# A change to a kernel

A Trainium2 kernel in raw Bass for eight cores. Each change is traced through the code before it is run; then its result is given, and at the end why.

## The inputs

From the reference program:

~~~python
kernel_name = 'mk_dlrm_tower_d1_rec_r8_b6b7fd'
~~~

The reference program's inputs, by name, type and shape, before any split over the cores:

~~~text
dense_ctx: float32 [1024, 16]
ids: int32 [1024, 32]
tbl_0: float32 [1250, 16]
tbl_1: float32 [1000, 16]
tbl_2: float32 [1250, 16]
tbl_3: float32 [12500, 16]
tbl_4: float32 [12500, 16]
tbl_5: float32 [1250, 16]
tbl_6: float32 [12500, 16]
tbl_7: float32 [125000, 16]
tbl_8: float32 [1000, 16]
tbl_9: float32 [12500, 16]
tbl_10: float32 [1000, 16]
tbl_11: float32 [1000, 16]
tbl_12: float32 [12500, 16]
tbl_13: float32 [12500, 16]
tbl_14: float32 [12500, 16]
tbl_15: float32 [1250, 16]
tbl_16: float32 [125000, 16]
tbl_17: float32 [125000, 16]
tbl_18: float32 [12500, 16]
tbl_19: float32 [125000, 16]
tbl_20: float32 [12500, 16]
tbl_21: float32 [1250, 16]
tbl_22: float32 [1250, 16]
tbl_23: float32 [1250, 16]
tbl_24: float32 [1000, 16]
tbl_25: float32 [12500, 16]
tbl_26: float32 [1250, 16]
tbl_27: float32 [12500, 16]
tbl_28: float32 [125000, 16]
tbl_29: float32 [125000, 16]
tbl_30: float32 [125000, 16]
tbl_31: float32 [1250, 16]
W_top1: float32 [272, 512]
b_top1: float32 [512]
W_top2: float32 [512, 256]
b_top2: float32 [256]
W_top3: float32 [256, 1]
L0_rec_W0: float32 [128, 1024]
L0_rec_b0: float32 [128]
L0_rec_W1: float32 [128, 2048]
L0_rec_b1: float32 [128]
L0_rec_W2: float32 [128, 2048]
L0_rec_b2: float32 [128]
~~~

## The kernel

This version passes the check below.

~~~python
from contextlib import ExitStack
import concourse.bass as bass
from concourse import mybir
F32 = mybir.dt.float32
F32R = mybir.dt.float32r
I32 = mybir.dt.int32
ALU = mybir.AluOpType
ACT = mybir.ActivationFunctionType
AXIS = mybir.AxisListType
CORES = 8
FIELDS, EMB, P = 32, 16, 128
HALF = P // 2
BATCH = 1024
SAMPLES = BATCH // CORES
CHUNK_S = (16, 32, 32, 32, 16)
CHUNKS = len(CHUNK_S)
START = [sum(CHUNK_S[:c]) for c in range(CHUNKS)]
WIDTH = [s * EMB for s in CHUNK_S]
WIDE = max(WIDTH)
GROUPS = [P // s for s in CHUNK_S]
PER_GROUP = [FIELDS // g for g in GROUPS]
GATHER_AT = [sum(PER_GROUP[:c]) for c in range(CHUNKS + 1)]
GATHERS = GATHER_AT[-1]
NAMES = "ABCDE"
COPIES = P // FIELDS
PAIRS = FIELDS // 4
DENSE, TOP1, TOP2 = 16, 512, 256
MAIN = ("0A", "1A", "0B", "2A", "1B", "1C", "2B", "1D", "2C", "1E", "2D", "2E")
INSIDE = {"1B": "0C", "1C": "0D", "1D": "0E"}
LAST = MAIN[-1]
STEPS = tuple(s for m in MAIN for s in (m, INSIDE.get(m)) if s)
RELU_ORDER = tuple(s for m in MAIN for s in (INSIDE.get(m), m) if s)
Z_ORDER = (2, 0, 1, 3, 4, 5, 6, 7)
CUT = {"1B": 3, "1C": 5, "1D": 5}
class Share:
    def __init__(self, dve, pe, pool):
        self.dve, self.pe, self.pool = dve.split(), pe.split(), pool
        self.dve_lows = tuple(int(x[1:]) for x in self.dve if x[0] == "d")
        self.split = tuple(i for i in Z_ORDER if i in self.dve_lows + pool)
        self.native = tuple(i for i in Z_ORDER if i not in self.split)
    def lows_until(self, i):
        return sum(x[0] == "d" for x in self.dve[:self.dve.index(f"z{i}") + 2])
FIRST = Share("z2 z0 z1 z3 d1 z4 z5 z6 d5 z7 d6", "N2 H0 H1 H3 L1 N4 H5 H6 L0 N7 L5 L3 L6", (0, 3))
FIVE = Share("z2 z0 z1 z3 d1 z4 z5 z6 z7 d6", "N2 H0 H1 H3 L1 N4 L0 H5 H6 L3 N7 L6 L5", (0, 3, 5))
SIX = Share("z2 z0 z1 z3 d1 z4 z5 z6 z7 d6", "H2 H0 H1 H3 L2 L1 N4 L0 H5 H6 N7 L3 L6 L5", (2, 0, 3, 5))
SEVEN = Share("z2 z0 z1 z3 d1 z4 z5 z6 d4 z7 d6", "H2 H0 H1 H3 L2 L1 H4 L0 H5 H6 L4 N7 L3 L6 L5",
              (2, 0, 3, 5))
SIX_POOL = Share("z2 z0 z1 z3 d1 z4 z5 z6 z7", "H2 H0 H1 H3 L2 L1 N4 L0 H5 H6 N7 L3 L5 L6", (2, 0, 3, 5, 6))
SHARE = {"1A": FIRST, "2A": FIVE, "1B": SIX, "1C": SIX_POOL, "2B": SIX, "1D": SIX_POOL, "2C": SIX,
         "1E": FIVE, "2D": SIX, "2E": SEVEN}
SPLIT = tuple(i for i in range(PAIRS) if any(i in s.split for s in SHARE.values()))
NATIVE = tuple(i for i in range(PAIRS) if any(i in s.native for s in SHARE.values()))
RELU_AFTER = 3
Z_RING, S_RING, Y_BANKS = 8, 5, 3
WARM_GATHER, WARM_TURNED, WARM_SELECTED, WARM_FIRST, WARM_SECOND = 25, 4, 2, 6, 8
TURN = {"0A": 1, "1A": 2, "2A": 3, "1C": 4}
TURN_AFTER = {"1A": "L3", "2A": "H6", "1C": "H5"}
X4, ROT16, ROT = 0, 1, 2
SLOTS = 6
def layer(step):
    return int(step[0])
def chunk(step):
    return NAMES.index(step[1])
def in_order(layer0, rest, cut):
    items = []
    for s in MAIN:
        own = [(s, k) for k in (layer0 if layer(s) == 0 else rest(s))]
        n = cut(s) if s in INSIDE else len(own)
        items += own[:n] + [(INSIDE[s], k) for k in layer0 if s in INSIDE] + own[n:]
    return items
def tally(items):
    return {item: n + 1 for n, item in enumerate(items)}
RING = in_order((0, 1), lambda s: Z_ORDER, lambda s: Z_ORDER.index(CUT[s]) + 1)
S_ITEMS = in_order((), lambda s: SHARE[s].split, lambda s: 0)
Z = tally(in_order((0, "16", 1), lambda s: Z_ORDER, lambda s: Z_ORDER.index(CUT[s]) + 1))
PE = tally(in_order((0, 1, "16"), lambda s: SHARE[s].pe, lambda s: SHARE[s].pe.index(f"H{CUT[s]}") + 1))
HI = tally(in_order(("16",), lambda s: SHARE[s].split, lambda s: SHARE[s].split.index(CUT[s]) + 1))
LO_DVE = tally(in_order(("16",), lambda s: SHARE[s].dve_lows, lambda s: SHARE[s].lows_until(CUT[s])))
LO_POOL = tally(in_order((), lambda s: SHARE[s].pool, lambda s: 0))
H = tally([s for s in RELU_ORDER if layer(s) < 2])
Y = tally(RELU_ORDER)
def build(nc, ids_d, table_d, eye_d, ident_d, select_d, w0_d, w0m_d, w16_d, w16m_d, w_split_d, w_native_d, bias_d,
          dense_d, top_w1, top_b1, top_w2, top_b2, top_w3, out_d):
    with ExitStack() as ctx:
        def sb(name, shape, dt=F32):
            return ctx.enter_context(nc.sbuf_tensor(name, shape, dt))
        def ps(name, shape):
            return ctx.enter_context(nc.psum_tensor(name, shape, F32))
        def sem(name):
            return ctx.enter_context(nc.semaphore(name))
        NS, NN = len(SPLIT), len(NATIVE)
        ids = sb("ids", [P, 2, GATHERS], I32)
        rows = sb("rows", [P, GATHERS], I32)
        gathered = sb("gathered", [P, GATHERS, EMB])
        eye = sb("eye", [P, CHUNK_S[0] + GROUPS[0]])
        ident = sb("ident", [P, P])
        xt = sb("xt", [P, CHUNKS, P])
        x0 = sb("x0", [P, SLOTS, WIDE])
        xrep = [sb(f"xrep_{c}", [P, FIELDS // 2, WIDE]) for c in "ab"]
        z_ring = sb("z_ring", [P, Z_RING, 2 * WIDE])
        zhi = sb("zhi", [P, S_RING, 2 * WIDE], F32R)
        zlo = sb("zlo", [P, S_RING, 2 * WIDE], F32R)
        z16 = sb("z16", [96, WIDE])
        z16s = sb("z16s", [96, WIDE], F32R)
        w0 = sb("w0", [P, 4, P])
        w16 = sb("w16", [96, P])
        w16s = sb("w16s", [96, P], F32R)
        w_hi = sb("w_hi", [P, 2, 2 * NS, P], F32R)
        w_lo = sb("w_lo", [P, 2, 2 * NS, P], F32R)
        w_nat = sb("w_nat", [P, 2, 2 * NN, P])
        bias = sb("bias", [P, 3])
        kept = [sb(f"kept_{c}", [P, 2, WIDE]) for c in "ab"]
        zsum = sb("zsum", [P, 2, SAMPLES])
        t3 = sb("t3", [P, 2])
        tb1 = sb("tb1", [P, 4])
        tb2 = sb("tb2", [P, 2])
        a1 = sb("a1", [P, 4, SAMPLES])
        a2 = sb("a2", [P, 2, SAMPLES])
        y_out = sb("y_out", [1, SAMPLES])
        stage = 2 * NS * P
        unused = xrep[1][:, :, :].rearrange("p t n -> p (t n)")
        warm = z_ring[:, Z_RING - 1, 0:P]
        w_stage = [unused[:, 0:stage].rearrange("p (t o) -> p t o", o=P),
                   xrep[0][:, 0:NS, WIDTH[0]:WIDTH[0] + 2 * P]]
        w0m = unused[:, stage:stage + 4 * P].rearrange("p (j o) -> p j o", j=4)
        w16m = unused[0:96, stage + 4 * P:stage + 5 * P]
        n = stage + 5 * P
        select_stage = unused[0:FIELDS, n:n + SLOTS * P].rearrange("p (s o) -> p s o", o=P)
        n += SLOTS * P
        x = unused[0:FIELDS, n:n + WIDTH[0]]
        n += WIDTH[0]
        spread = unused[:, n:n + EMB * FIELDS].rearrange("p (e f) -> p e f", f=FIELDS)
        top = x0[:, :, :].rearrange("p s n -> p (s n)")
        n1, n2 = 2 * TOP1, 2 * TOP1 + 4 * TOP2
        t1 = top[:, 0:n1].rearrange("p (k n) -> p k n", k=2)
        t2 = top[:, n1:n2].rearrange("p (k n) -> p k n", k=4)
        td = top[0:DENSE, n2:n2 + TOP1]
        dense = top[0:DENSE, n2 + TOP1:n2 + TOP1 + SAMPLES]
        select = zhi[0:FIELDS, 0, 0:SLOTS * P].rearrange("p (s o) -> p s o", o=P)
        x_hi, x_lo = zhi[0:FIELDS, 1, 0:WIDTH[0]], zlo[0:FIELDS, 1, 0:WIDTH[0]]
        x_dram = [nc.dram_tensor(f"x_dram_{c}", [2 * FIELDS, WIDTH[c]], F32, kind="Internal").ap()
                  for c in range(CHUNKS)]
        y_all = ps("y", [P, Y_BANKS, WIDE])
        y = [y_all[:, n, :] for n in range(Y_BANKS)]
        h_all = ps("h", [P, 4, WIDE])
        h_bank = (0, 1, 2, 0, 1)
        h = [h_all[:, n, 0:w] for n, w in zip(h_bank, WIDTH)]
        spare = h_all[:, 3, :]
        turned = ps("turned", [P, WIDE])
        selected_pair = [y_all[:, 1:3, 0:WIDTH[0]], h_all[:, 2:4, 0:WIDTH[0]]]
        selected_slot = [bank[:, 0:WIDTH[0]] for bank in
                         (h_all[:, 0, :], h_all[:, 1, :], y[1], y[2], h_all[:, 2, :], spare)]
        def y_of(step):
            return y[STEPS.index(step) % Y_BANKS][:, 0:WIDTH[chunk(step)]]
        top1_bank = [spare, turned[:, :], h[2], y_of("1E")]
        top2_bank = [h[4], h[3]]
        top3_bank = y_of("2D")
        ids_in = sem("ids_in")
        w0_in = sem("w0_in")
        w16_in = sem("w16_in")
        bias_in = sem("bias_in")
        split_in = [sem(f"split_in_{n}") for n in (1, 2)]
        native_in = [sem(f"native_in_{n}") for n in (1, 2)]
        top_in = sem("top_in")
        rows_made = sem("rows_made")
        rows_in = [sem(f"rows_in_{c}") for c in NAMES.lower()]
        warm_ready = sem("warm_ready")
        select_ready = sem("select_ready")
        spread_ready = sem("spread_ready")
        turned_ready = sem("turned_ready")
        x_ready = sem("x_ready")
        x_hi_ready = sem("x_hi_ready")
        x_lo_ready = sem("x_lo_ready")
        selected = sem("selected")
        x4_ready = sem("x4_ready")
        xt_ready = sem("xt_ready")
        x_stored = sem("x_stored")
        x0_in = sem("x0_in")
        xrep_in = [[sem(f"xrep_in_{c}{q}") for q in range(4)] for c in "ab"]
        w0_ready = sem("w0_ready")
        whi_ready = sem("whi_ready")
        wlo_ready = sem("wlo_ready")
        z_ready = sem("z_ready")
        hi_ready = sem("hi_ready")
        lo_dve_ready = sem("lo_dve_ready")
        lo_pool_ready = sem("lo_pool_ready")
        pe_done = sem("pe_done")
        h_ready = sem("h_ready")
        y_read = sem("y_read")
        folded = sem("folded")
        sum_pool = sem("sum_pool")
        sum_dve = sem("sum_dve")
        top1_done = sem("top1_done")
        top2_done = sem("top2_done")
        top3_done = sem("top3_done")
        a1_act = sem("a1_act")
        a1_dve = sem("a1_dve")
        a2_act = sem("a2_act")
        a2_dve = sem("a2_dve")
        y_out_ready = sem("y_out_ready")
        out_stored = sem("out_stored")
        SUMS = [(s, layer(s) - 1) for s in STEPS if layer(s) and s != LAST]
        SUM = {s: n + 1 for n, (s, _) in enumerate(SUMS)}
        def z_pair_of(step, i):
            return z_ring[:, RING.index((step, i)) % Z_RING, 0:2 * WIDTH[chunk(step)]]
        def slot(step, i):
            return S_ITEMS.index((step, i)) % S_RING
        def hi_of(step, i):
            return zhi[:, slot(step, i), 0:2 * WIDTH[chunk(step)]]
        def lo_of(step, i):
            return zlo[:, slot(step, i), 0:2 * WIDTH[chunk(step)]]
        def before(items, item, n):
            at = items.index(item) - n
            return items[at] if at >= 0 else None
        def low_made(eng, step, i):
            if i in SHARE[step].pool:
                eng.wait_ge(lo_pool_ready, LO_POOL[step, i])
            else:
                eng.wait_ge(lo_dve_ready, LO_DVE[step, i])
        def low_slot_free(eng, step, i):
            old = before(S_ITEMS, (step, i), S_RING)
            if old:
                eng.wait_ge(pe_done, PE[old[0], f"L{old[1]}"])
        def as_staged(w, n):
            return w[:, n].rearrange("p (t k) o -> p t (k o)", k=2) if n else w[:, n]
        block = ctx.enter_context(nc.Block())
        @block.sync
        def _(sp):
            sp.dma_start(ids[...], ids_d).then_inc(ids_in, 16)
            for to, src in ((eye[...], eye_d), (w0[...], w0_d), (w0m, w0m_d)):
                sp.dma_start(to, src).then_inc(w0_in, 16)
            for to, src in ((w16[...], w16_d), (w16m, w16m_d), (select_stage, select_d)):
                sp.dma_start(to, src).then_inc(w16_in, 16)
            sp.dma_start(w_stage[0], w_split_d[:, 0]).then_inc(split_in[0], 16)
            for to, src in ((bias[...], bias_d), (ident[...], ident_d)):
                sp.dma_start(to, src).then_inc(bias_in, 16)
            sp.wait_ge(rows_in[0], 16 * PER_GROUP[0])
            sp.dma_start(w_stage[1], w_split_d[:, 1].rearrange("p (t k) o -> p t (k o)", k=2)
                         ).then_inc(split_in[1], 16)
            def x_rows(q, row, steps):
                return bass.AP(tensor=x_dram[q].tensor, offset=row * WIDTH[q],
                               ap=[[step * WIDTH[q], n] for step, n in steps] + [[1, WIDTH[q]]])
            def replicate(q, n):
                for j in range(2):
                    sp.dma_start(xrep[q % 2][HALF * j:HALF * (j + 1), 4 * n:4 * n + 4, 0:WIDTH[q]],
                                 x_rows(q, 8 * n + j, [(0, HALF), (2, 4)])
                                 ).then_inc(xrep_in[q % 2][n], 16)
            def fetch_first():
                sp.wait_ge(x_ready, 1)
                sp.dma_start(x_dram[0][0:FIELDS, :], x).then_inc(x_stored, 16)
                sp.dma_start(w_nat[:, 0], w_native_d[:, 0]).then_inc(native_in[0], 16)
                sp.wait_ge(x_stored, 16)
                for n in (1, 0):
                    replicate(0, n)
            def store(q):
                sp.wait_ge(xt_ready, q)
                for r in range(2):
                    sp.dma_start(bass.AP(tensor=x_dram[q].tensor, offset=r * FIELDS * WIDTH[q],
                                         ap=[[CHUNK_S[q], PER_GROUP[q] * EMB],
                                             [PER_GROUP[q] * WIDTH[q], GROUPS[q]], [1, CHUNK_S[q]]]),
                                 xt[0:PER_GROUP[q] * EMB, q, :].rearrange("p (j b) -> p j b", j=GROUPS[q])
                                 ).then_inc(x_stored, 16)
            def fetch_x0(q):
                sp.wait_ge(z_ready, Z["0" + NAMES[q - 1], 1])
                sp.wait_ge(x_stored, 16 + 32 * q)
                for r in range(COPIES):
                    part = slice(FIELDS * r, FIELDS * (r + 1))
                    sp.dma_start(x0[part, X4:ROT, 0:WIDTH[q]], x_rows(q, 0, [(1, FIELDS), (16, 2)])
                                 ).then_inc(x0_in, 16)
                    sp.dma_start(x0[part, ROT:SLOTS, 0:WIDTH[q]], x_rows(q, r, [(1, FIELDS), (4, 4)])
                                 ).then_inc(x0_in, 16)
            def fetch_xrep(q, quarters=(1, 0, 2, 3)):
                for n in quarters:
                    if q >= 2:
                        sp.wait_ge(z_ready, Z["2" + NAMES[q - 2], 2 * n + 1])
                    replicate(q, n)
            fetch_first()
            replicate(0, 2)
            store(1)
            replicate(0, 3)
            fetch_x0(1)
            sp.dma_start(w_nat[:, 1], w_native_d[:, 1]).then_inc(native_in[1], 16)
            sp.wait_ge(turned_ready, 1)
            sp.wait_ge(x_lo_ready, 1)
            sp.wait_ge(w0_ready, 2)
            sp.wait_ge(wlo_ready, 2)
            sp.wait_ge(select_ready, 1)
            replicate(1, 1)
            store(2)
            replicate(1, 0)
            fetch_x0(2)
            for n in (2, 3):
                replicate(1, n)
            sp.wait_ge(wlo_ready, 3)
            store(3)
            fetch_xrep(2, (1, 0, 2))
            fetch_x0(3)
            fetch_xrep(2, (3,))
            store(4)
            fetch_xrep(3, (1, 0))
            fetch_x0(4)
            fetch_xrep(3, (2, 3))
            sp.wait_ge(z_ready, Z["0" + NAMES[-1], 1])
            fetch_xrep(4)
            sp.dma_start(t1, top_w1[0:2 * P, :].rearrange("(k p) n -> p k n", p=P)
                         ).then_inc(top_in, 16)
            sp.dma_start(td, top_w1[2 * P:2 * P + DENSE, :]).then_inc(top_in, 16)
            sp.dma_start(t2, top_w2.rearrange("(k p) n -> p k n", p=P)).then_inc(top_in, 16)
            for to, src in ((dense, dense_d), (t3[...], top_w3), (tb1[...], top_b1), (tb2[...], top_b2)):
                sp.dma_start(to, src).then_inc(top_in, 16)
            sp.wait_ge(y_out_ready, 1)
            sp.dma_start(out_d.rearrange("n a -> a n"), y_out[...]).then_inc(out_stored, 16)
            sp.wait_ge(out_stored, 16)
        TOP_LOADS = 7
        @block.gpsimd
        def _(pool):
            def gather(first, last):
                for n in range(first, last):
                    q = max(c for c in range(CHUNKS) if GATHER_AT[c] <= n)
                    nc.gpsimd.indirect_dma_start(
                        out=gathered[:, n, :], out_offset=None, in_=table_d,
                        in_offset=bass.IndirectOffsetOnAxis(ap=rows[:, n:n + 1], axis=0),
                    ).then_inc(rows_in[q], 16)
            def low(step, i):
                pool.wait_ge(hi_ready, HI[step, i])
                low_slot_free(pool, step, i)
                nc.gpsimd.tensor_tensor(lo_of(step, i), z_pair_of(step, i),
                                        hi_of(step, i).bitcast(F32), ALU.subtract).then_inc(lo_pool_ready, 1)
            def sum_part(step):
                q, part = chunk(step), layer(step) - 1
                v = kept[q % 2][:, part, 0:WIDTH[q]]
                n0 = 3 * (SUM[step] - 1)
                pool.wait_ge(y_read, Y[step])
                width = WIDTH[q] // 2
                for n in range(3):
                    nc.gpsimd.tensor_tensor(v[:, 0:width], v[:, 0:width], v[:, width:2 * width],
                                            ALU.add).then_inc(folded, 1)
                    pool.wait_ge(folded, n0 + n + 1)
                    width //= 2
                nc.gpsimd.tensor_tensor(zsum[:, part, START[q]:START[q] + CHUNK_S[q]],
                                        v[:, 0:width], v[:, width:2 * width],
                                        ALU.add).then_inc(sum_pool, 1)
            GATHERS_FIRST = 20
            GATHERS_AFTER = {"1A": (0, 8), "2A": (0, 0, 4)}
            SUM_AT = {"2A": "1A", "1B": "2A", "1C": "1B", "2B": "1C", "1D": "2B", "2C": "1D", "1E": "2C",
                      "2D": "1E", "2E": "2D"}
            pool.wait_ge(ids_in, 16)
            nc.gpsimd.tensor_tensor(
                rows[...], ids[:, 0, :], ids[:, 1, :], ALU.add).then_inc(rows_made, 1)
            pool.wait_ge(rows_made, 1)
            gather(0, GATHERS_FIRST)
            gathers = GATHERS_FIRST
            for step in MAIN:
                for k, i in enumerate(SHARE[step].pool if layer(step) else ()):
                    low(step, i)
                    if step in GATHERS_AFTER:
                        gather(gathers, gathers + GATHERS_AFTER[step][k])
                        gathers += GATHERS_AFTER[step][k]
                    if i == RELU_AFTER and step in SUM_AT:
                        sum_part(SUM_AT[step])
            assert gathers == GATHERS
        @block.scalar
        def _(act):
            def copy(to, src):
                return nc.scalar.activation(to, src, ACT.Copy)
            def turn_out(q):
                act.wait_ge(turned_ready, q + 1)
                copy(xt[0:PER_GROUP[q] * EMB, q, :], turned[0:PER_GROUP[q] * EMB, 0:P]
                     ).then_inc(xt_ready, 1)
            def high(step, i):
                act.wait_ge(z_ready, Z[step, i])
                old = before(S_ITEMS, (step, i), S_RING)
                if old:
                    act.wait_ge(pe_done, PE[old[0], f"H{old[1]}"])
                    low_made(act, *old)
                copy(hi_of(step, i), z_pair_of(step, i)).then_inc(hi_ready, 1)
            def high16(step):
                act.wait_ge(z_ready, Z[step, "16"])
                if chunk(step):
                    act.wait_ge(pe_done, PE["0" + NAMES[chunk(step) - 1], "16"])
                w = WIDTH[chunk(step)]
                copy(z16s[:, 0:w], z16[:, 0:w]).then_inc(hi_ready, 1)
            up, down = slice(HALF, P), slice(0, HALF)
            def relu(step):
                n, c = layer(step), chunk(step)
                act.wait_ge(pe_done, PE[step, SHARE[step].pe[-1] if n else "16"])
                yy, v = y_of(step), kept[c % 2][:, :, 0:WIDTH[c]]
                if n == 2:
                    if c >= 2:
                        act.wait_ge(sum_pool, SUM["2" + NAMES[c - 2]])
                    nc.scalar.activation(v[:, 1, :], yy[:, :], ACT.Relu,
                                         bias=bias[:, 2:3]).then_inc(y_read, 1)
                    return
                on, off = (up, down) if n == 0 else (down, up)
                to = h[c]
                if n == 0 and h_bank[c] in h_bank[:c]:
                    act.wait_ge(z_ready, Z["2" + NAMES[h_bank.index(h_bank[c])], Z_ORDER[-1]])
                nc.scalar.activation(to[on, :], yy[on, :], ACT.Relu, bias=bias[on, n:n + 1])
                nc.scalar.activation(to[off, :], yy[on, :], ACT.Relu,
                                     bias=bias[on, n:n + 1]).then_inc(h_ready, 1)
                if c >= 2 and n == 0:
                    act.wait_ge(sum_pool, SUM["1" + NAMES[c - 2]])
                nc.scalar.activation(v[off, 0, :], yy[off, :], ACT.Relu,
                                     bias=bias[off, n:n + 1]).then_inc(y_read, 1)
            act.wait_ge(w16_in, 48)
            copy(select, select_stage).then_inc(select_ready, 1)
            act.wait_ge(w0_ready, 2)
            copy(w16s[...], w16[...]).then_inc(whi_ready, 1)
            act.wait_ge(split_in[0], 16)
            copy(as_staged(w_hi, 0), w_stage[0]).then_inc(whi_ready, 1)
            act.wait_ge(turned_ready, 1)
            copy(x, turned[0:FIELDS, 0:WIDTH[0]]).then_inc(x_ready, 1)
            act.wait_ge(x_ready, 1)
            copy(x_hi, x).then_inc(x_hi_ready, 1)
            act.wait_ge(selected, X4 + 1)
            copy(x0[:, X4, 0:WIDTH[0]], selected_slot[X4]).then_inc(x4_ready, 1)
            act.wait_ge(bias_in, 32)
            high16("0A")
            act.wait_ge(split_in[1], 16)
            copy(as_staged(w_hi, 1), w_stage[1]).then_inc(whi_ready, 1)
            relu("0A")
            turn_out(TURN["0A"])
            for step, last in zip(MAIN[1:], MAIN):
                if layer(step) == 0:
                    if step in TURN:
                        turn_out(TURN[step])
                    high16(step)
                    relu(last)
                    continue
                for i in SHARE[step].split:
                    high(step, i)
                    if i == RELU_AFTER and last != "0A":
                        relu(last)
                    if step in INSIDE and i == CUT[step]:
                        high16(INSIDE[step])
                if step in TURN:
                    turn_out(TURN[step])
                if step in INSIDE:
                    relu(INSIDE[step])
            relu(LAST)
            act.wait_ge(top_in, 16 * TOP_LOADS)
            for m in (0, 2):
                act.wait_ge(top1_done, m + 1)
                nc.scalar.activation(a1[:, m, :], top1_bank[m][:, 0:SAMPLES], ACT.Relu,
                                     bias=tb1[:, m:m + 1]).then_inc(a1_act, 1)
            act.wait_ge(top2_done, 1)
            nc.scalar.activation(a2[:, 0, :], top2_bank[0][:, 0:SAMPLES], ACT.Relu,
                                 bias=tb2[:, 0:1]).then_inc(a2_act, 1)
        @block.vector
        def _(dve):
            def slot_free(step, i):
                old = before(RING, (step, i), Z_RING)
                if not old:
                    return
                s, n = old
                if layer(s) == 0:
                    dve.wait_ge(pe_done, PE[s, n])
                elif n in SHARE[s].native:
                    dve.wait_ge(pe_done, PE[s, f"N{n}"])
                else:
                    low_made(dve, s, n)
            def z_pair(step, i):
                c, n = chunk(step), layer(step)
                if i == Z_ORDER[0]:
                    dve.wait_ge(h_ready, H[f"{n - 1}{step[1]}"])
                if n == 1:
                    dve.wait_ge(xrep_in[c % 2][i // 2], 32 * (c // 2 + 1))
                slot_free(step, i)
                nc.vector.tensor_tensor(
                    z_pair_of(step, i).rearrange("p (t n) -> p t n", t=2),
                    xrep[c % 2][:, 2 * i:2 * i + 2, 0:WIDTH[c]],
                    h[c][:, None, :].to_broadcast([P, 2, WIDTH[c]]), ALU.mult).then_inc(z_ready, 1)
            def low(step, i):
                dve.wait_ge(hi_ready, HI[step, i])
                low_slot_free(dve, step, i)
                nc.vector.tensor_tensor(lo_of(step, i), z_pair_of(step, i),
                                        hi_of(step, i).bitcast(F32), ALU.subtract).then_inc(lo_dve_ready, 1)
            def layer0(step):
                c = chunk(step)
                w = WIDTH[c]
                x4 = x0[:, X4:X4 + 1, 0:w]
                shifted16 = x0[0:96, ROT16, 0:w]
                shifted = [x0[:, n:n + 2, 0:w] for n in (ROT, ROT + 2)]
                if c:
                    dve.wait_ge(x0_in, 16 * 2 * COPIES * c)
                else:
                    shifted16, shifted = selected_slot[ROT16][0:96, :], selected_pair
                    dve.wait_ge(x4_ready, 1)
                def pair(i):
                    if c == 0:
                        dve.wait_ge(selected, 3 * i + 3)
                    slot_free(step, i)
                    nc.vector.tensor_tensor(
                        z_pair_of(step, i).rearrange("p (t n) -> p t n", t=2), shifted[i],
                        x4.to_broadcast([P, 2, w]), ALU.mult).then_inc(z_ready, 1)
                pair(0)
                if c == 0:
                    dve.wait_ge(selected, 4)
                else:
                    dve.wait_ge(lo_dve_ready, LO_DVE["0" + NAMES[c - 1], "16"])
                nc.vector.tensor_tensor(z16[:, 0:w], shifted16, x0[0:96, X4, 0:w], ALU.mult
                                        ).then_inc(z_ready, 1)
                pair(1)
            def low16(step):
                dve.wait_ge(hi_ready, HI[step, "16"])
                mid, w = slice(FIELDS, HALF), WIDTH[chunk(step)]
                nc.vector.tensor_tensor(z16s[mid, 0:w], z16[mid, 0:w], z16s[mid, 0:w].bitcast(F32),
                                        ALU.subtract).then_inc(lo_dve_ready, 1)
            def w_low(n):
                nc.vector.tensor_tensor(as_staged(w_lo, n), w_stage[n], as_staged(w_hi, n).bitcast(F32),
                                        ALU.subtract).then_inc(wlo_ready, 1)
            nc.vector.memset(warm, 0.0).then_inc(warm_ready, 1)
            dve.wait_ge(w0_in, 3 * 16)
            nc.vector.tensor_tensor(w0[...], w0[...], w0m, ALU.add).then_inc(w0_ready, 1)
            dve.wait_ge(w16_in, 3 * 16)
            nc.vector.tensor_tensor(w16[...], w16[...], w16m, ALU.add).then_inc(w0_ready, 1)
            dve.wait_ge(whi_ready, 1)
            dve.wait_ge(w0_ready, 2)
            third = slice(HALF, 96)
            nc.vector.tensor_tensor(w16s[third, :], w16[third, :], w16s[third, :].bitcast(F32),
                                    ALU.subtract).then_inc(wlo_ready, 1)
            dve.wait_ge(rows_in[0], 16 * PER_GROUP[0])
            j, k = GROUPS[0], PER_GROUP[0]
            nc.vector.tensor_tensor(
                spread.rearrange("p e (j k) -> p e j k", j=j),
                gathered[:, 0:k, :].rearrange("p k e -> p e k")[:, :, None, :].to_broadcast([P, EMB, j, k]),
                eye[:, None, CHUNK_S[0]:, None].to_broadcast([P, EMB, j, k]), ALU.mult
            ).then_inc(spread_ready, 1)
            dve.wait_ge(x_hi_ready, 1)
            nc.vector.tensor_tensor(x_lo, x, x_hi.bitcast(F32), ALU.subtract).then_inc(x_lo_ready, 1)
            layer0("0A")
            low16("0A")
            dve.wait_ge(whi_ready, 2)
            w_low(0)
            for step in MAIN[1:]:
                if layer(step) == 0:
                    if step == "0B":
                        dve.wait_ge(whi_ready, 3)
                        w_low(1)
                    layer0(step)
                    low16(step)
                    continue
                for item, earlier in zip(SHARE[step].dve, (None,) + tuple(SHARE[step].dve)):
                    (z_pair if item[0] == "z" else low)(step, int(item[1:]))
                    if step in INSIDE:
                        if item == f"z{CUT[step]}":
                            layer0(INSIDE[step])
                        if earlier == f"z{CUT[step]}":
                            low16(INSIDE[step])
            dve.wait_ge(y_read, Y[LAST])
            q = CHUNKS - 1
            nc.vector.tensor_reduce(zsum[:, 1, START[q]:START[q] + CHUNK_S[q]],
                                    kept[q % 2][:, 1, 0:WIDTH[q]].rearrange("p (e b) -> p b e", e=EMB),
                                    AXIS.X, ALU.add).then_inc(sum_dve, 1)
            dve.wait_ge(top_in, 16 * TOP_LOADS)
            for m in (1, 3):
                dve.wait_ge(top1_done, m + 1)
                nc.vector.tensor_scalar(a1[:, m, :], top1_bank[m][:, 0:SAMPLES], tb1[:, m:m + 1], 0.0,
                                        ALU.add, ALU.max).then_inc(a1_dve, 1)
            dve.wait_ge(top2_done, 2)
            nc.vector.tensor_scalar(a2[:, 1, :], top2_bank[1][:, 0:SAMPLES], tb2[:, 1:2], 0.0,
                                    ALU.add, ALU.max).then_inc(a2_dve, 1)
            dve.wait_ge(top3_done, 1)
            nc.vector.tensor_copy(y_out[...], top3_bank[0:1, 0:SAMPLES]).then_inc(y_out_ready, 1)
        @block.tensor
        def _(pe):
            def turn_first():
                pe.wait_ge(spread_ready, 1)
                for e in range(EMB):
                    op = nc.tensor.matmul(turned[0:FIELDS, e * CHUNK_S[0]:(e + 1) * CHUNK_S[0]],
                                          spread[:, e, :], eye[:, 0:CHUNK_S[0]], start=True, stop=True)
                op.then_inc(turned_ready, 1)
            def select_x():
                pe.wait_ge(x_hi_ready, 1)
                for slots in (X4, ROT, ROT + 1), (ROT16, ROT + 2, ROT + 3):
                    for n in slots:
                        nc.tensor.matmul(selected_slot[n], select[:, n, :], x_hi,
                                         start=True, stop=False)
                    pe.wait_ge(x_lo_ready, 1)
                    for n in slots:
                        nc.tensor.matmul(selected_slot[n], select[:, n, :], x_lo,
                                         start=False, stop=True).then_inc(selected, 1)
            def keep_warm(n, bank=y[0], operand=warm):
                for _ in range(n):
                    nc.tensor.matmul(bank[:, 0:P], operand, operand, start=True, stop=True)
            def turn(q):
                if q > 1:
                    pe.wait_ge(xt_ready, q - 1)
                else:
                    pe.wait_ge(x_ready, 1)
                pe.wait_ge(rows_in[q], 16 * PER_GROUP[q])
                nc.tensor.matmul(turned[0:PER_GROUP[q] * EMB, 0:P],
                                 gathered[:, GATHER_AT[q]:GATHER_AT[q + 1], :].rearrange("p k e -> p (k e)"),
                                 ident[:, :], start=True, stop=True, is_transpose=True
                                 ).then_inc(turned_ready, 1)
            def y_free(step):
                old = before(STEPS, step, Y_BANKS)
                if old:
                    pe.wait_ge(y_read, Y[old])
            def layer0(step):
                y_free(step)
                yy, width = y_of(step), WIDTH[chunk(step)]
                for i in range(2):
                    pe.wait_ge(z_ready, Z[step, i])
                    for k in range(2):
                        op = nc.tensor.matmul(yy, w0[:, 2 * i + k, :],
                                              z_pair_of(step, i)[:, k * width:(k + 1) * width],
                                              start=(i == 0 and k == 0), stop=False)
                    op.then_inc(pe_done, 1)
                pe.wait_ge(lo_dve_ready, LO_DVE[step, "16"])
                nc.tensor.matmul(yy, w16s[:, :], z16s[:, 0:width], start=False, stop=True).then_inc(pe_done, 1)
            def item_of(step, item):
                kind, i = item[0], int(item[1:])
                n, width = layer(step) - 1, WIDTH[chunk(step)]
                first, final = item == SHARE[step].pe[0], item == SHARE[step].pe[-1]
                if kind == "N":
                    pe.wait_ge(z_ready, Z[step, i])
                    at = NATIVE.index(i)
                    terms = [(w_nat[:, n, 2 * at + k, :], z_pair_of(step, i), k) for k in range(2)]
                else:
                    at = SPLIT.index(i)
                    if kind == "H":
                        pe.wait_ge(hi_ready, HI[step, i])
                        terms = [(w[:, n, 2 * at + k, :], hi_of(step, i), k)
                                 for k in range(2) for w in (w_hi, w_lo)]
                    else:
                        low_made(pe, step, i)
                        terms = [(w_hi[:, n, 2 * at + k, :], lo_of(step, i), k) for k in range(2)]
                for t, (w, z, k) in enumerate(terms):
                    op = nc.tensor.matmul(y_of(step), w, z[:, k * width:(k + 1) * width],
                                          start=(first and t == 0),
                                          stop=(final and t == len(terms) - 1))
                op.then_inc(pe_done, 1)
            pe.wait_ge(warm_ready, 1)
            keep_warm(WARM_GATHER)
            pe.wait_ge(w0_in, 3 * 16)
            turn_first()
            pe.wait_ge(select_ready, 1)
            keep_warm(WARM_TURNED)
            select_x()
            keep_warm(WARM_SELECTED)
            pe.wait_ge(w0_ready, 2)
            pe.wait_ge(wlo_ready, 1)
            layer0("0A")
            pe.wait_ge(bias_in, 32)
            keep_warm(WARM_FIRST, y[1], ident[:, :])
            turn(TURN["0A"])
            pe.wait_ge(native_in[0], 16)
            pe.wait_ge(wlo_ready, 2)
            for step in MAIN[1:]:
                if layer(step) == 0:
                    keep_warm(WARM_SECOND, y_of(step), ident[:, :])
                    layer0(step)
                    continue
                y_free(step)
                if step == "2A":
                    pe.wait_ge(native_in[1], 16)
                    pe.wait_ge(wlo_ready, 3)
                if step == LAST:
                    pe.wait_ge(top_in, 16 * TOP_LOADS)
                    pe.wait_ge(sum_pool, SUM["1E"])
                    pe.wait_ge(xt_ready, CHUNKS - 1)
                    pe.wait_ge(z_ready, Z["2C", Z_ORDER[-1]])
                    for m in range(4):
                        out = slice(m * P, (m + 1) * P)
                        if m == 3:
                            pe.wait_ge(y_read, Y["1E"])
                        nc.tensor.matmul(top1_bank[m][:, 0:SAMPLES], t1[:, 0, out], zsum[:, 0, :],
                                         start=True, stop=False)
                        nc.tensor.matmul(top1_bank[m][:, 0:SAMPLES], td[:, out], dense,
                                         start=False, stop=False)
                for item in SHARE[step].pe:
                    item_of(step, item)
                    if step in TURN and item == TURN_AFTER[step]:
                        turn(TURN[step])
                    if step in INSIDE and item == f"H{CUT[step]}":
                        layer0(INSIDE[step])
            pe.wait_ge(sum_pool, SUM["2D"])
            pe.wait_ge(sum_dve, 1)
            for m in range(4):
                nc.tensor.matmul(top1_bank[m][:, 0:SAMPLES], t1[:, 1, m * P:(m + 1) * P], zsum[:, 1, :],
                                 start=False, stop=True).then_inc(top1_done, 1)
            for m in range(2):
                for k in range(4):
                    if m == 0:
                        if k % 2 == 0:
                            pe.wait_ge(a1_act, k // 2 + 1)
                        else:
                            pe.wait_ge(a1_dve, k // 2 + 1)
                    op = nc.tensor.matmul(top2_bank[m][:, 0:SAMPLES], t2[:, k, m * P:(m + 1) * P],
                                          a1[:, k, :], start=(k == 0), stop=(k == 3))
                op.then_inc(top2_done, 1)
            for k in range(2):
                if k == 0:
                    pe.wait_ge(a2_act, 1)
                else:
                    pe.wait_ge(a2_dve, 1)
                op = nc.tensor.matmul(top3_bank[0:1, 0:SAMPLES], t3[:, k:k + 1], a2[:, k, :],
                                      start=(k == 0), stop=(k == 1))
            op.then_inc(top3_done, 1)
def kernel(**inputs):
    import numpy as np
    import concourse.bacc as bacc
    from concourse.bass_utils import run_bass_kernel_spmd
    a = {k: np.asarray(v) for k, v in inputs.items()}
    swap = np.r_[HALF:P, 0:HALF]
    g = np.arange(FIELDS)
    d = np.arange(16)
    w0 = a["L0_rec_W0"].reshape(P, FIELDS, FIELDS)
    near = (g[None, :] + d[:, None]) % FIELDS
    rows = np.broadcast_to(g[None, :], near.shape)
    tiles = lambda w: np.ascontiguousarray(
        w.reshape(P, 4, 4, FIELDS).transpose(2, 3, 1, 0).reshape(P, 4, P))
    mirror = w0[:, near, rows].copy()
    mirror[:, 0, :] = 0
    triple = np.zeros((2, 3, FIELDS, P), w0.dtype)
    low = np.arange(16)
    triple[0, :, :16, :] = w0[:, low, low + 16].T
    triple[1, :, :16, :] = w0[:, low + 16, low].T
    w12 = np.stack([a["L0_rec_W1"][swap], a["L0_rec_W2"]])
    w12 = w12.reshape(2, P, FIELDS // 2, P).transpose(3, 0, 2, 1)
    pick = lambda pairs: np.ascontiguousarray(w12[:, :, [2 * i + k for i in pairs for k in (0, 1)]])
    columns = lambda v: np.ascontiguousarray(v.reshape(-1, P).T)
    sizes = [a[f"tbl_{f}"].shape[0] for f in range(FIELDS)]
    first = np.array([sum(sizes[:f]) for f in range(FIELDS)], np.int32)
    def laid_out(values):
        return np.concatenate([
            values[START[q]:START[q] + CHUNK_S[q]].reshape(CHUNK_S[q], GROUPS[q], PER_GROUP[q])
            .transpose(1, 0, 2).reshape(P, PER_GROUP[q]) for q in range(CHUNKS)], axis=1)
    first = laid_out(np.broadcast_to(first, (SAMPLES, FIELDS)))
    ids = [np.stack([laid_out(v), first], axis=1) for v in a["ids"].reshape(CORES, SAMPLES, FIELDS)]
    part = np.arange(P)
    takes = [part, part + 16] + [part + part // FIELDS + 4 * j for j in range(4)]
    select = np.zeros((FIELDS, SLOTS, P), np.float32)
    select[np.stack(takes) % FIELDS, np.arange(SLOTS)[:, None], part[None, :]] = 1
    shared = {
        "table": np.concatenate([a[f"tbl_{f}"] for f in range(FIELDS)]),
        "eye": np.concatenate([np.tile(np.eye(CHUNK_S[0], dtype=np.float32), (GROUPS[0], 1)),
                               np.repeat(np.eye(GROUPS[0], dtype=np.float32), CHUNK_S[0], axis=0)], axis=1),
        "ident": np.eye(P, dtype=np.float32), "select": select,
        "w0": tiles(w0[:, rows, near]), "w0m": tiles(mirror),
        "w16": triple[0].reshape(96, P), "w16m": triple[1].reshape(96, P),
        "w_split": pick(SPLIT), "w_native": pick(NATIVE),
        "bias": np.ascontiguousarray(np.stack([a["L0_rec_b0"], a["L0_rec_b1"][swap],
                                               a["L0_rec_b2"]], axis=1)),
        "top_w1": a["W_top1"], "top_b1": columns(a["b_top1"]), "top_w2": a["W_top2"],
        "top_b2": columns(a["b_top2"]), "top_w3": columns(a["W_top3"]),
    }
    cores = [{"ids": ids[c],
              "dense": np.ascontiguousarray(a["dense_ctx"][c * SAMPLES:(c + 1) * SAMPLES].T),
              **shared} for c in range(CORES)]
    nc = bacc.Bacc("TRN2", target_bir_lowering=False, num_devices=1)
    ap = {k: nc.dram_tensor(f"in_{k}", v.shape, mybir.dt.from_np(v.dtype), kind="ExternalInput").ap()
          for k, v in cores[0].items()}
    out = nc.dram_tensor("out_y", (SAMPLES, 1), F32, kind="ExternalOutput").ap()
    build(nc, ap["ids"], ap["table"], ap["eye"], ap["ident"],
          ap["select"], ap["w0"], ap["w0m"], ap["w16"], ap["w16m"],
          ap["w_split"], ap["w_native"], ap["bias"], ap["dense"], ap["top_w1"], ap["top_b1"],
          ap["top_w2"], ap["top_b2"], ap["top_w3"], out)
    got = run_bass_kernel_spmd(nc, [{f"in_{k}": v for k, v in core.items()} for core in cores],
                               core_ids=list(range(CORES)))
    return np.concatenate([got.results[c]["out_y"] for c in range(CORES)])
~~~

## The check

Each version is built for the chip and then run in the instruction-level simulator with its race detector on. The run must end, and the outputs must be finite and agree with the reference within bounds. A version can fail by a data race, a semaphore race, a deadlock, NaN or inf, wrong values, a read of memory that it has not written, or a refusal by the build. The simulator fills memory that was never written with NaN and refuses most reads of bytes that still belong to an earlier tile.

## Change 1, to the kernel above

~~~diff
--- before.py
+++ after.py
@@ -23,6 +23,9 @@
 GATHERS = GATHER_AT[-1]
 NAMES = "ABCDE"
 COPIES = P // FIELDS
+PARITY_COPIES = 8
+XREP_AT = (FIELDS // 2 * WIDE // 2, 0, 0, 0, 0)
+XREP_FREE = {2: (None, None, 3, 7), 3: (1, 3, 5, 7), 4: (1, 1, 3, 3)}
 PAIRS = FIELDS // 4
 DENSE, TOP1, TOP2 = 16, 512, 256
 MAIN = ("0A", "1A", "0B", "2A", "1B", "1C", "2B", "1D", "2C", "1E", "2D", "2E")
@@ -55,6 +58,7 @@
 WARM_GATHER, WARM_TURNED, WARM_SELECTED, WARM_FIRST, WARM_SECOND = 25, 4, 2, 6, 8
 TURN = {"0A": 1, "1A": 2, "2A": 3, "1C": 4}
 TURN_AFTER = {"1A": "L3", "2A": "H6", "1C": "H5"}
+COPY_AT = {"1A": (1, 1), "2A": (2, 3), "1B": (3, 3), "2B": (4, 3)}
 X4, ROT16, ROT = 0, 1, 2
 SLOTS = 6
 def layer(step):
@@ -96,7 +100,7 @@
         ident = sb("ident", [P, P])
         xt = sb("xt", [P, CHUNKS, P])
         x0 = sb("x0", [P, SLOTS, WIDE])
-        xrep = [sb(f"xrep_{c}", [P, FIELDS // 2, WIDE]) for c in "ab"]
+        xrep = [sb(f"xrep_{c}", [P, FIELDS // 2 * WIDE]) for c in "ab"]
         z_ring = sb("z_ring", [P, Z_RING, 2 * WIDE])
         zhi = sb("zhi", [P, S_RING, 2 * WIDE], F32R)
         zlo = sb("zlo", [P, S_RING, 2 * WIDE], F32R)
@@ -118,10 +122,10 @@
         a2 = sb("a2", [P, 2, SAMPLES])
         y_out = sb("y_out", [1, SAMPLES])
         stage = 2 * NS * P
-        unused = xrep[1][:, :, :].rearrange("p t n -> p (t n)")
+        unused = xrep[1]
         warm = z_ring[:, Z_RING - 1, 0:P]
         w_stage = [unused[:, 0:stage].rearrange("p (t o) -> p t o", o=P),
-                   xrep[0][:, 0:NS, WIDTH[0]:WIDTH[0] + 2 * P]]
+                   xrep[0][:, 0:stage].rearrange("p (t o) -> p t o", o=P)]
         w0m = unused[:, stage:stage + 4 * P].rearrange("p (j o) -> p j o", j=4)
         w16m = unused[0:96, stage + 4 * P:stage + 5 * P]
         n = stage + 5 * P
@@ -140,6 +144,8 @@
         x_hi, x_lo = zhi[0:FIELDS, 1, 0:WIDTH[0]], zlo[0:FIELDS, 1, 0:WIDTH[0]]
         x_dram = [nc.dram_tensor(f"x_dram_{c}", [2 * FIELDS, WIDTH[c]], F32, kind="Internal").ap()
                   for c in range(CHUNKS)]
+        xe_dram = [nc.dram_tensor(f"xe_dram_{c}", [2 * PARITY_COPIES, FIELDS // 2, WIDTH[c]], F32,
+                                  kind="Internal").ap() for c in range(CHUNKS)]
         y_all = ps("y", [P, Y_BANKS, WIDE])
         y = [y_all[:, n, :] for n in range(Y_BANKS)]
         h_all = ps("h", [P, 4, WIDE])
@@ -175,6 +181,7 @@
         x4_ready = sem("x4_ready")
         xt_ready = sem("xt_ready")
         x_stored = sem("x_stored")
+        xe_stored = sem("xe_stored")
         x0_in = sem("x0_in")
         xrep_in = [[sem(f"xrep_in_{c}{q}") for q in range(4)] for c in "ab"]
         w0_ready = sem("w0_ready")
@@ -221,8 +228,15 @@
             old = before(S_ITEMS, (step, i), S_RING)
             if old:
                 eng.wait_ge(pe_done, PE[old[0], f"L{old[1]}"])
-        def as_staged(w, n):
-            return w[:, n].rearrange("p (t k) o -> p t (k o)", k=2) if n else w[:, n]
+        def xrep_pair(c, i):
+            w = WIDTH[c]
+            return xrep[c % 2][:, XREP_AT[c] + 2 * i * w:XREP_AT[c] + (2 * i + 2) * w
+                               ].rearrange("p (t n) -> p t n", t=2)
+        def x_rows(q, row, steps):
+            return bass.AP(tensor=x_dram[q].tensor, offset=row * WIDTH[q],
+                           ap=[[step * WIDTH[q], n] for step, n in steps] + [[1, WIDTH[q]]])
+        def parity_copies(q, j):
+            return xe_dram[q][j * PARITY_COPIES:(j + 1) * PARITY_COPIES, :, :].rearrange("a t n -> t a n")
         block = ctx.enter_context(nc.Block())
         @block.sync
         def _(sp):
@@ -235,49 +249,44 @@
             for to, src in ((bias[...], bias_d), (ident[...], ident_d)):
                 sp.dma_start(to, src).then_inc(bias_in, 16)
             sp.wait_ge(rows_in[0], 16 * PER_GROUP[0])
-            sp.dma_start(w_stage[1], w_split_d[:, 1].rearrange("p (t k) o -> p t (k o)", k=2)
-                         ).then_inc(split_in[1], 16)
-            def x_rows(q, row, steps):
-                return bass.AP(tensor=x_dram[q].tensor, offset=row * WIDTH[q],
-                               ap=[[step * WIDTH[q], n] for step, n in steps] + [[1, WIDTH[q]]])
+            sp.dma_start(w_stage[1], w_split_d[:, 1]).then_inc(split_in[1], 16)
             def replicate(q, n):
-                for j in range(2):
-                    sp.dma_start(xrep[q % 2][HALF * j:HALF * (j + 1), 4 * n:4 * n + 4, 0:WIDTH[q]],
-                                 x_rows(q, 8 * n + j, [(0, HALF), (2, 4)])
-                                 ).then_inc(xrep_in[q % 2][n], 16)
+                w = WIDTH[q]
+                run = FIELDS // 2 * w
+                sp.dma_start(xrep[q % 2][:, XREP_AT[q] + 4 * n * w:XREP_AT[q] + 4 * (n + 1) * w],
+                             bass.AP(tensor=xe_dram[q].tensor, offset=4 * n * w,
+                                     ap=[[run, 2 * PARITY_COPIES], [0, P // (2 * PARITY_COPIES)], [1, 4 * w]])
+                             ).then_inc(xrep_in[q % 2][n], 16)
             def fetch_first():
                 sp.wait_ge(x_ready, 1)
-                sp.dma_start(x_dram[0][0:FIELDS, :], x).then_inc(x_stored, 16)
+                for j in range(2):
+                    sp.dma_start(parity_copies(0, j),
+                                 x[j::2, None, :].to_broadcast([FIELDS // 2, PARITY_COPIES, WIDTH[0]])
+                                 ).then_inc(xe_stored, 16)
                 sp.dma_start(w_nat[:, 0], w_native_d[:, 0]).then_inc(native_in[0], 16)
-                sp.wait_ge(x_stored, 16)
+                sp.wait_ge(xe_stored, 32)
                 for n in (1, 0):
                     replicate(0, n)
-            def store(q):
-                sp.wait_ge(xt_ready, q)
-                for r in range(2):
-                    sp.dma_start(bass.AP(tensor=x_dram[q].tensor, offset=r * FIELDS * WIDTH[q],
-                                         ap=[[CHUNK_S[q], PER_GROUP[q] * EMB],
-                                             [PER_GROUP[q] * WIDTH[q], GROUPS[q]], [1, CHUNK_S[q]]]),
-                                 xt[0:PER_GROUP[q] * EMB, q, :].rearrange("p (j b) -> p j b", j=GROUPS[q])
-                                 ).then_inc(x_stored, 16)
             def fetch_x0(q):
                 sp.wait_ge(z_ready, Z["0" + NAMES[q - 1], 1])
-                sp.wait_ge(x_stored, 16 + 32 * q)
-                for r in range(COPIES):
+                sp.wait_ge(x_stored, 32 * q)
+                for r in (0, 2, 1, 3):
                     part = slice(FIELDS * r, FIELDS * (r + 1))
                     sp.dma_start(x0[part, X4:ROT, 0:WIDTH[q]], x_rows(q, 0, [(1, FIELDS), (16, 2)])
                                  ).then_inc(x0_in, 16)
                     sp.dma_start(x0[part, ROT:SLOTS, 0:WIDTH[q]], x_rows(q, r, [(1, FIELDS), (4, 4)])
                                  ).then_inc(x0_in, 16)
             def fetch_xrep(q, quarters=(1, 0, 2, 3)):
+                sp.wait_ge(xe_stored, 32 * (q + 1))
                 for n in quarters:
-                    if q >= 2:
-                        sp.wait_ge(z_ready, Z["2" + NAMES[q - 2], 2 * n + 1])
+                    if q in XREP_FREE:
+                        last = XREP_FREE[q][n]
+                        if last is not None:
+                            sp.wait_ge(z_ready, Z["2" + NAMES[q - 2], last])
                     replicate(q, n)
             fetch_first()
-            replicate(0, 2)
-            store(1)
-            replicate(0, 3)
+            for n in (2, 3):
+                replicate(0, n)
             fetch_x0(1)
             sp.dma_start(w_nat[:, 1], w_native_d[:, 1]).then_inc(native_in[1], 16)
             sp.wait_ge(turned_ready, 1)
@@ -285,18 +294,13 @@
             sp.wait_ge(w0_ready, 2)
             sp.wait_ge(wlo_ready, 2)
             sp.wait_ge(select_ready, 1)
-            replicate(1, 1)
-            store(2)
-            replicate(1, 0)
+            fetch_xrep(1, (1, 0))
             fetch_x0(2)
-            for n in (2, 3):
-                replicate(1, n)
+            fetch_xrep(1, (2, 3))
             sp.wait_ge(wlo_ready, 3)
-            store(3)
             fetch_xrep(2, (1, 0, 2))
             fetch_x0(3)
             fetch_xrep(2, (3,))
-            store(4)
             fetch_xrep(3, (1, 0))
             fetch_x0(4)
             fetch_xrep(3, (2, 3))
@@ -367,6 +371,21 @@
                 act.wait_ge(turned_ready, q + 1)
                 copy(xt[0:PER_GROUP[q] * EMB, q, :], turned[0:PER_GROUP[q] * EMB, 0:P]
                      ).then_inc(xt_ready, 1)
+                act.wait_ge(xt_ready, q)
+                for r in range(2):
+                    act.dma_start(bass.AP(tensor=x_dram[q].tensor, offset=r * FIELDS * WIDTH[q],
+                                          ap=[[CHUNK_S[q], PER_GROUP[q] * EMB],
+                                              [PER_GROUP[q] * WIDTH[q], GROUPS[q]], [1, CHUNK_S[q]]]),
+                                  xt[0:PER_GROUP[q] * EMB, q, :].rearrange("p (j b) -> p j b", j=GROUPS[q])
+                                  ).then_inc(x_stored, 16)
+            def copy_parities(q):
+                act.wait_ge(x_stored, 32 * q)
+                w = WIDTH[q]
+                for j in range(2):
+                    act.dma_start(parity_copies(q, j),
+                                  bass.AP(tensor=x_dram[q].tensor, offset=j * w,
+                                          ap=[[2 * w, FIELDS // 2], [0, PARITY_COPIES], [1, w]])
+                                  ).then_inc(xe_stored, 16)
             def high(step, i):
                 act.wait_ge(z_ready, Z[step, i])
                 old = before(S_ITEMS, (step, i), S_RING)
@@ -407,7 +426,7 @@
             act.wait_ge(w0_ready, 2)
             copy(w16s[...], w16[...]).then_inc(whi_ready, 1)
             act.wait_ge(split_in[0], 16)
-            copy(as_staged(w_hi, 0), w_stage[0]).then_inc(whi_ready, 1)
+            copy(w_hi[:, 0], w_stage[0]).then_inc(whi_ready, 1)
             act.wait_ge(turned_ready, 1)
             copy(x, turned[0:FIELDS, 0:WIDTH[0]]).then_inc(x_ready, 1)
             act.wait_ge(x_ready, 1)
@@ -417,7 +436,7 @@
             act.wait_ge(bias_in, 32)
             high16("0A")
             act.wait_ge(split_in[1], 16)
-            copy(as_staged(w_hi, 1), w_stage[1]).then_inc(whi_ready, 1)
+            copy(w_hi[:, 1], w_stage[1]).then_inc(whi_ready, 1)
             relu("0A")
             turn_out(TURN["0A"])
             for step, last in zip(MAIN[1:], MAIN):
@@ -431,6 +450,8 @@
                     high(step, i)
                     if i == RELU_AFTER and last != "0A":
                         relu(last)
+                    if COPY_AT.get(step, (0, None))[1] == i:
+                        copy_parities(COPY_AT[step][0])
                     if step in INSIDE and i == CUT[step]:
                         high16(INSIDE[step])
                 if step in TURN:
@@ -464,11 +485,11 @@
                 if i == Z_ORDER[0]:
                     dve.wait_ge(h_ready, H[f"{n - 1}{step[1]}"])
                 if n == 1:
-                    dve.wait_ge(xrep_in[c % 2][i // 2], 32 * (c // 2 + 1))
+                    dve.wait_ge(xrep_in[c % 2][i // 2], 16 * (c // 2 + 1))
                 slot_free(step, i)
                 nc.vector.tensor_tensor(
                     z_pair_of(step, i).rearrange("p (t n) -> p t n", t=2),
-                    xrep[c % 2][:, 2 * i:2 * i + 2, 0:WIDTH[c]],
+                    xrep_pair(c, i),
                     h[c][:, None, :].to_broadcast([P, 2, WIDTH[c]]), ALU.mult).then_inc(z_ready, 1)
             def low(step, i):
                 dve.wait_ge(hi_ready, HI[step, i])
@@ -507,7 +528,7 @@
                 nc.vector.tensor_tensor(z16s[mid, 0:w], z16[mid, 0:w], z16s[mid, 0:w].bitcast(F32),
                                         ALU.subtract).then_inc(lo_dve_ready, 1)
             def w_low(n):
-                nc.vector.tensor_tensor(as_staged(w_lo, n), w_stage[n], as_staged(w_hi, n).bitcast(F32),
+                nc.vector.tensor_tensor(w_lo[:, n], w_stage[n], w_hi[:, n].bitcast(F32),
                                         ALU.subtract).then_inc(wlo_ready, 1)
             nc.vector.memset(warm, 0.0).then_inc(warm_ready, 1)
             dve.wait_ge(w0_in, 3 * 16)
~~~

### Trace

1. The hunks, in order.
 - Constants: `PARITY_COPIES = 8`, `XREP_AT = (4096, 0, 0, 0, 0)`, `XREP_FREE`, `COPY_AT`.
 - `xrep` becomes flat, [P, 8192] fp32. `unused` and `w_stage[1]` are re-cut from it.
 - New DRAM tensors `xe_dram`, [16, 16, w], and a new semaphore `xe_stored`.
 - Helpers `xrep_pair` and `parity_copies` are added, `x_rows` moves up out of the SP section; `as_staged` goes.
 - SP: `replicate` is one DMA, `fetch_first` writes `xe_dram[0]` from `x`, `store` goes, the `x_stored` threshold becomes `32 * q`, and `fetch_xrep` waits on `xe_stored` and `XREP_FREE`.
 - ACT: `turn_out` issues the store, and `copy_parities` issues the DRAM copies.
 - DVE: the `xrep_in` threshold is halved; `z_pair` and `w_low` use the new views.

2. Space in `xrep`. `xrep` stays 16*512 = 8192 elements per partition. SPLIT is pairs 0 to 6, so NS = 7 and `stage` = 1792. `w_stage[1]` is `xrep[0][0:1792]`; chunk 0 has w = 256 and sits at 4096..8192, so the two are disjoint. In `xrep[1]` the early buffers end at 1792+512+128+768+256+512 = 3968. Both `w_hi[:, n]` and `w_stage[n]` are [P, 14, 128], and no use of `as_staged` is left. This closes.

3. Does a replicated row hold the right field? Partition p reads copy a = p//8, because the source is `[[run, 16], [0, 8], [1, 4 * w]]`. Copies 0..7 are j = 0 and 8..15 are j = 1, so partitions 0..63 get parity 0. Entry t is row 2t+j, both from `x[j::2, ...]` and from `offset=j * w`, step `2 * w`. The old source was row 8n+j+2k, the same row for t = 4n+k. `xrep_pair` reads pair i at `2 * i * w`. The values agree. The destination is [128, 4w] against a source of [16, 8, 4w]; the element counts match. Whether the builder accepts the different grouping is not shown, and no verdict rests on it.

4. Is any `xrep` region overwritten early?
 - q=2, w=512: quarter n covers 2048n..2048n+2048. Quarters 0 and 1 fall on 0..4096, which held only `w_stage[1]`; `sp.wait_ge(wlo_ready, 3)` precedes, and `w_low(1)` itself waited for `whi_ready` 3. Quarter 2 covers 4096..6144, chunk-0 pairs 0..3, with the last reader in `Z_ORDER` being pair 3. Quarter 3 waits for 7.
 - q=3: quarter n against chunk-1 pairs 2n and 2n+1; (1, 3, 5, 7) are the last of each.
 - q=4, w=256: quarter n covers 1024n..1024n+1024, exactly chunk-2 pair n. The order 2, 0, 1, 3 makes waits (1, 1, 3, 3) sufficient.
 - q=1: SP waits for `turned_ready`, `x_lo_ready`, `w0_ready` 2, `wlo_ready` 2 and `select_ready`. The new DMA reads of `x` ended at `xe_stored` 32.
 All closed.

5. `xrep_in` now gets 16 per quarter per chunk. Chunk c waits for `16 * (c // 2 + 1)`: 16, 32, 48. The chunk c+2 load is issued after a chunk-c layer-2 product, which follows the layer-1 wait. For q=2 quarters 0 and 1 there is no `XREP_FREE` wait, but `fetch_x0(2)` before them needs `Z["0B", 1]`, which DVE reaches after all of 1A and its xrep waits. Closed.

6. `x_stored`. Could a store of q+1 fill the count for q? `turn_out(1)` stores after 0A. `copy_parities(1)` in 1A runs `act.wait_ge(x_stored, 32)` before `turn_out(2)` at the end of 1A. `copy_parities(2)` waits for 64 in 2A before `turn_out(3)`. `copy_parities(3)` waits for 96 in 1B before `turn_out(4)` after 1C. Each store pair has landed before the next is issued, so SP's waits `32 * q` have one meaning. The source `xt` is complete through `act.wait_ge(xt_ready, q)`. Closed.

7. `xe_stored`, first level. SP issues two DMAs and waits for 32. Could `copy_parities(1)` on ACT fill that count? It follows `high("1A", 1)`, which waits for `z_ready`. DVE's first 1A pair, i = 2, waits for `xrep_in[0][1]`, and that DMA was issued after `sp.wait_ge(xe_stored, 32)`. Ordered; closed.

8. `xe_stored`, second level. `fetch_xrep(1, (1, 0))` runs `sp.wait_ge(xe_stored, 64)`, meaning both DMAs of `copy_parities(1)`. ACT issues `copy_parities(2)` in 2A after i = 3, with two more `then_inc(xe_stored, 16)`. What stands between the two calls?
 - On ACT: `act.wait_ge(x_stored, 64)`, which proves that the stores of chunk 2 landed, not that the copies of chunk 1 did. No ACT line waits on `xe_stored`.
 - Through `high("2A", 3)`: DVE's 2A products use chunk 0's `xrep`; the layer-2 branch waits only for `h_ready` and ring slots.
 - Through `relu("0B")`: it needs `layer0("0B")`, thus `x0_in` from `fetch_x0(1)`, which waited for `x_stored` 32 and is issued before SP's wait for 64.
 - Through PE in 2A: `native_in[1]` and `wlo_ready` 3, also ahead of that wait on SP or independent of it.
 - Pool's lows and gathers in 1A and 2A depend on none of it.
 The first consumer of chunk 1's `xrep` is 1B, after 2A. So nothing makes `copy_parities(2)` wait until 64 has been reached.

9. Can the shared ACT queue supply the order? The Trainium skill, in its DMA page, says that HWDGE completion is not FIFO per issuing engine, and that two DMAs in flight on one semaphore let a later one's engine completions fill an earlier one's count; it asks for one semaphore per in-flight slot. Here 32 + 16 + part of the other chunk-1 copy + part of a chunk-2 copy can reach 64 while part of `xe_dram[1]` is unwritten. SP then issues `replicate(1, 1)` on unwritten bytes. The wait for 64 can be met by different increments.

10. The same at later levels. The wait for 96 in `fetch_xrep(2)` comes after `fetch_xrep(1, (2, 3))`, while `copy_parities(3)` follows `high("1B", 3)`, needing only quarters 1 and 0 of chunk 1. Unordered again. The wait for 128 comes in `fetch_xrep(3)`; `copy_parities(4)` in 2B follows 1C, which proves that 96 was passed, not 128.

11. Deadlock. ACT's waits are on its own earlier stores. SP's `xe_stored` 64, 96, 128 and 160 are fed in 1A, 2A, 1B and 2B, before 1B, 1C, 1D and 1E need the data. `fetch_x0(3)` follows a 2A wait and feeds 0D in 1C. No cycle appears.

12. Weighing. Layout, region reuse and `x_stored` hold. The one fault is `xe_stored`: three of its waits share the semaphore with DMA increments that may already be in flight. On a schedule where chunk 1's copies finish long before 2A the values would be right, so wrong numbers are not the first sign; the detector meets the ambiguous wait. The lesser risk is the grouping in `replicate`'s operands at build. The forecast is a semaphore race on `xe_stored`.

Verdict before the run: it fails with a semaphore race (chance of passing: 22 in 100).

### Result

The version passed the check. It also gave the right result on a Trainium2 chip.

## Why change 1 passed

A near version failed with a data race:

~~~text
RaceCondition: Single-core race (core 0)
WRITE(xrep_a) without proper synchronization with prior op READ(xrep_a) which is DVE instruction #33, but this WRITE is only synchronized with DVE instructions through #31. The current op is SDMA packets on HWDGE queue of SP (qSPDynamicHW) engines 0,1,2,3,4,5,6,7,8,9,10,11,12,13,14,15 (#39 on engine 0).
Prior Instruction I-875 : DVE TensorTensor wait:S[lo_dve_ready]>=4 out=[dt.float32@z_ring_set:[[8192, 128], [1, 512]]] in=[dt.float32@xrep_a_set+2048:[[8192, 128], [1, 512]], dt.float32@h_set:[[2048, 128], [0, 2], [1, 256]]] op=AluOpType.mult  update:S[z_ready]++1
[cut]
~~~

From that version to this one:

~~~diff
--- before.py
+++ after.py
@@ -25,4 +25,6 @@
 COPIES = P // FIELDS
 PARITY_COPIES = 8
+XREP_AT = (FIELDS // 2 * WIDE // 2, 0, 0, 0, 0)
+XREP_FREE = {2: (None, None, 3, 7), 3: (1, 3, 5, 7), 4: (1, 1, 3, 3)}
 PAIRS = FIELDS // 4
 DENSE, TOP1, TOP2 = 16, 512, 256
@@ -124,6 +126,5 @@
         warm = z_ring[:, Z_RING - 1, 0:P]
         w_stage = [unused[:, 0:stage].rearrange("p (t o) -> p t o", o=P),
-                   xrep[0][:, FIELDS // 2 * WIDTH[0]:FIELDS // 2 * WIDTH[0] + stage].rearrange(
-                       "p (t o) -> p t o", o=P)]
+                   xrep[0][:, 0:stage].rearrange("p (t o) -> p t o", o=P)]
         w0m = unused[:, stage:stage + 4 * P].rearrange("p (j o) -> p j o", j=4)
         w16m = unused[0:96, stage + 4 * P:stage + 5 * P]
@@ -230,5 +231,6 @@
         def xrep_pair(c, i):
             w = WIDTH[c]
-            return xrep[c % 2][:, 2 * i * w:(2 * i + 2) * w].rearrange("p (t n) -> p t n", t=2)
+            return xrep[c % 2][:, XREP_AT[c] + 2 * i * w:XREP_AT[c] + (2 * i + 2) * w
+                               ].rearrange("p (t n) -> p t n", t=2)
         def x_rows(q, row, steps):
             return bass.AP(tensor=x_dram[q].tensor, offset=row * WIDTH[q],
@@ -252,5 +254,5 @@
                 w = WIDTH[q]
                 run = FIELDS // 2 * w
-                sp.dma_start(xrep[q % 2][:, 4 * n * w:4 * (n + 1) * w],
+                sp.dma_start(xrep[q % 2][:, XREP_AT[q] + 4 * n * w:XREP_AT[q] + 4 * (n + 1) * w],
                              bass.AP(tensor=xe_dram[q].tensor, offset=4 * n * w,
                                      ap=[[run, 2 * PARITY_COPIES], [0, P // (2 * PARITY_COPIES)], [1, 4 * w]])
@@ -278,6 +280,8 @@
                 sp.wait_ge(xe_stored, 32 * (q + 1))
                 for n in quarters:
-                    if q >= 2:
-                        sp.wait_ge(z_ready, Z["2" + NAMES[q - 2], 2 * n + 1])
+                    if q in XREP_FREE:
+                        last = XREP_FREE[q][n]
+                        if last is not None:
+                            sp.wait_ge(z_ready, Z["2" + NAMES[q - 2], last])
                     replicate(q, n)
             fetch_first()
~~~

The easiest break is the reuse of `xrep[0]` by chunk 2, whose quarters are twice as wide as chunk 0's. `XREP_AT` puts chunk 0 at 4096 to 8192. Quarters 0 and 1 of chunk 2 (0 to 4096) then meet only `w_stage[1]`, covered by `sp.wait_ge(wlo_ready, 3)`. Quarter 2 covers chunk 0's pairs 0 to 3, and quarter 3 covers pairs 4 to 7. `XREP_FREE[2]` waits for 3 and 7, the last of each in `Z_ORDER`.

The near version kept chunk 0 at 0 and waited for `2 * n + 1`. Quarter 1, loaded first, waited for pair 3 yet wrote 2048 to 4096, where pairs 4 to 7 lie. The message fits. The read at `xrep_a_set+2048` into slot 0 of `z_ring` is 2A's pair 4, with `lo_dve_ready` at 4 from 1A's `d6`. In the order `z3 d1 z4`, #31 is pair 3 and #33 is pair 4. The message as cut prints no destination, but of chunk 2's quarters only quarter 1 covers 2048 to 2560, and its wait for pair 3 matches "only synchronized with DVE instructions through #31".

`xe_stored` also holds. The next chunk's stores follow `copy_parities` on ACT's queue, and `act.wait_ge(x_stored, 32 * q)` precedes the next copies.

The trace in hindsight. Step 8 went wrong at "not that the copies of chunk 1 did". It treated `act.wait_ge(x_stored, 64)` as proof of the stores alone.

The Trainium skill's DMA page says a semaphore increment is a strongly ordered write, landing after every earlier write from that SDMA engine. ACT issues `copy_parities(1)` in 1A after i = 1, then `turn_out(2)` at the end of 1A. The copies have 16 as outermost size and the stores 128 (64 for chunk 4), so by that page's rule each uses all 16 engines. All of `x_stored` 64 therefore implies `xe_stored` 64 before chunk 2's copies are issued. Steps 9 and 10 fall the same way: chunk 2's copies precede `turn_out(3)`, and chunk 3's precede `turn_out(4)`.

Step 9 quoted the non-FIFO warning without counting engines; that warning concerns a later DMA on fewer engines. The second fault it named, two DMAs in flight filling one count, is absent between chunks, because chunk 1's copies have landed before chunk 2's are issued. Step 12 and the verdict rest on the same error. Step 4 closed the region reuse correctly.

To carry over. Where DMAs of one queue share a semaphore, check whether a waited-for later DMA on the same 16 engines already proves the earlier ones landed. Where a buffer is reused at another row width, map each new slice to the old slices it covers and to their last reader.
